# A change to a kernel

A Trainium2 kernel in raw Bass. Each change is traced through the code before it is run; then its result is given, and at the end why.

## The inputs

The reference program's inputs, by name, type and shape:

~~~text
x: float32 [32, 56, 128]
ctx_1024: float32 [32, 1500, 128]
mask_BxS2_bk0: bool [32, 1500]
L0_attn_in_proj_w: float32 [512, 128]
L0_attn_A_log: float32 [256, 16]
L0_attn_B_mat: float32 [256, 16]
L0_attn_C_mat: float32 [256, 16]
L0_attn_out_proj_w: float32 [128, 256]
L0_attn_ln_w: float32 [128]
L0_attn_ln_b: float32 [128]
L0_xattn_ln_x_g: float32 [128]
L0_xattn_ln_x_b: float32 [128]
L0_xattn_ln_l_g: float32 [128]
L0_xattn_ln_l_b: float32 [128]
L0_xattn_q_gamma: float32 [64]
L0_xattn_k_gamma: float32 [64]
L0_xattn_W_q: float32 [128, 128]
L0_xattn_W_kv: float32 [128, 256]
L0_xattn_W_out: float32 [128, 128]
L0_xattn_b_out: float32 [128]
L0_ffn_router_w: float32 [8, 128]
L0_ffn_w1: float32 [128, 1024]
L0_ffn_w2: float32 [1024, 128]
L1_attn_norm_scale: float32 [128]
L1_attn_in_proj_w: float32 [128, 512]
L1_attn_in_proj_b: float32 [512]
L1_attn_out_proj_w: float32 [256, 128]
L1_attn_out_proj_b: float32 [128]
L1_attn_dt_in_w: float32 [256, 64]
L1_attn_dt_in_b: float32 [64]
L1_attn_dt_out_w: float32 [64, 256]
L1_attn_dt_out_b: float32 [256]
L1_attn_b_proj_w: float32 [256, 16]
L1_attn_b_proj_b: float32 [16]
L1_attn_c_proj_w: float32 [256, 16]
L1_attn_c_proj_b: float32 [16]
L1_attn_conv_kernel: float32 [4, 256]
L1_attn_conv_bias: float32 [256]
L1_attn_a_log: float32 [256, 16]
L1_attn_d: float32 [256]
L1_attn_dt_bias: float32 [256]
L1_xattn_Wq: float32 [128, 128]
L1_xattn_bq: float32 [128]
L1_xattn_Wkv: float32 [128, 256]
L1_xattn_bkv: float32 [256]
L1_xattn_Wp: float32 [128, 128]
L1_xattn_bp: float32 [128]
L1_ffn_gate_weight: float32 [8, 128]
L1_ffn_e_score_correction_bias: float32 [8]
L1_ffn_gate_proj: float32 [8, 64, 128]
L1_ffn_up_proj: float32 [8, 64, 128]
L1_ffn_down_proj: float32 [8, 128, 64]
~~~

## The kernel

This version passes the check below. Parts that the changes do not touch are left out, as marked.

~~~python
from contextlib import ExitStack, contextmanager
from dataclasses import dataclass
import numpy as np
import concourse.bass as bass
from concourse import mybir
ALU = mybir.AluOpType
ACT = mybir.ActivationFunctionType
F32 = mybir.dt.float32
BF16 = mybir.dt.bfloat16
U8 = mybir.dt.uint8
AX = mybir.AxisListType.X
RMAX = bass.bass_isa.ReduceOp.max
P = 128
B, L, D = 32, 56, 128
T = B * L
T2 = 2 * L
NT = T // T2
NC = 4
CH = T // NC
BC = B // NC
TPC = NT // NC
INNER = 256
DS = 16
S2 = 1500
KP = 125
# ... lines 26 to 28 left out
E = 8
NEG = -(2.0 ** 100)
# ... lines 31 to 34 left out
        self.sem, self.base = sem, 0
# ... lines 36 to 40 left out
class Core:
# ... lines 42 to 46 left out
    def sb(self, name, shape, dt=F32):
        return self.ctx.enter_context(self.nc.sbuf_tensor(name, shape, dt))
    def sem(self, name):
        if self.lent is None:
            return self.ctx.enter_context(self.nc.semaphore(name))
        self.lent.append(self.nc.alloc_semaphore(name=name))
# ... lines 53 to 60 left out
        def sb(name, shape, dt=F32):
            return ctx.enter_context(core.nc.sbuf_tensor(f"{stage}_{name}", shape, dt))
# ... lines 63 to 67 left out
    core.lent = []
# ... lines 69 to 72 left out
    core.lent = None
# ... lines 74 to 76 left out
def over(ap, shape):
    return ap.broadcast_to(shape)
def stage_constants(core):
    nc = core.nc
    core.ident = core.sb("ident", [P, P])
    core.ident2 = core.sb("ident2", [P, P])
# ... lines 83 to 89 stand in the diff
    core.up, core.down = core.sb("w_up", [D, E, P]), core.sb("w_down", [P, E, D])
    core.route0, core.route1 = core.sb("w_route0", [D, E]), core.sb("w_route1", [D, E])
    core.route_bias = core.sb("w_route_bias", [T2, E])
    core.loaded0, core.loaded1 = core.sem("w_loaded0"), core.sem("w_loaded1")
# ... lines 94 to 123 left out
def mamba_weights(core, ctx):
    H2 = INNER // P
    sb, _ = ctx.enter_context(scope(core, "mw"))
# ... lines 127 to 133 stand in the diff
    for dst, src in ((m.col[:, :, :], d["L1_attn_channels"].rearrange("(h p) k -> p h k", p=P)),
                     (m.alog[:, :, :], d["L1_attn_a_log"].rearrange("(h p) s -> p h s", p=P)),
# ... lines 136 to 138 left out
                     (m.wdt_out[:, :], d["L1_attn_dt_out_w"]),
                     (m.dtb[:, :], d["L1_attn_dt_in_b"].rearrange("(p a) -> p a", a=1)),
# ... lines 141 to 148 stand in the diff
            sp.dma_start(m.bcb[at, :], d[f"L1_attn_{w}_proj_b"].rearrange("(p a) -> p a", a=1)).then_inc(m.loaded, 16)
@dataclass
# ... lines 151 to 160 left out
    sb, _ = ctx.enter_context(scope(core, "cw"))
    core.causal = CausalWeights(
        wqkv=sb("wqkv", [D, 3, D]), bqk=sb("bqk", [D, 2]), cT=sb("cT", [D, T]), wp=sb("wp", [P, D]), bv2=sb("bv2", [P, 2]),
        bp=sb("bp", [T2, D]), loaded=core.sem("cw_loaded"))
def load_causal(core, sp):
    d, w = core.dram, core.causal
    for dst, src in ((w.wqkv[:, 0, :], d["L1_xattn_Wq"]), (w.wqkv[:, 1:3, :], d["L1_xattn_Wkv"].rearrange("i (k o) -> i k o", k=2)),
                     (w.bqk[:, :], d["L1_xattn_bqk"]), (w.cT[:, :], d["ctx_headT"]),
                     (w.wp[:, :], d["L1_xattn_Wp_split"]),
                     (w.bv2[0:64, :], d["L1_xattn_bv_split"]), (w.bv2[64:P, :], d["L1_xattn_bv_split"]),
                     (w.bp[:, :], d["L1_xattn_bp"].partition_broadcast(T2))):
        sp.dma_start(dst, src).then_inc(w.loaded, 16)
def stage_norm(core, name, project=None, doubled=False, rms=False, gain=None, shift=None,
# ... lines 174 to 176 left out
        core.shared(s) for s in ("n_proj", "n_stats", "n_moments", "n_scales", "n_normed", "n_turned"))
    squared, roots = core.shared("n_squared"), core.shared("n_roots")
# ... lines 179 to 181 left out
        keep = core.x_tm if residual else sb("keep", [T2, NT, D])
# ... lines 183 to 224 left out
                def normalise(c):
                    tiles = slice(c * TPC, (c + 1) * TPC)
                    ve.wait_ge(roots.sem, roots(c + 1))
                    ve.reciprocal(rstd[:, tiles], std[:, tiles]).then_inc(scales.sem, 1)
                    ve.wait_ge(scales.sem, scales(c + 1))
                    for n in range(c * TPC, (c + 1) * TPC):
                        if rms:
                            last = ve.tensor_scalar(keep[:, n, :], value(n), rstd[:, n:n + 1], None, ALU.mult)
                        else:
                            last = ve.tensor_scalar(keep[:, n, :], value(n), mv[:, n, 0:1], rstd[:, n:n + 1], ALU.subtract, ALU.mult)
                    last.then_inc(normed.sem, 1)
# ... lines 236 to 280 left out
NG = INNER * DS // P
CPG = P // DS
RB = 32
TC = 4
NCH = L // TC
RC = 3
W = NG * B
def pair_of_chunks(c):
    other = NCH - 1 - c
    return slice(c, other + 1, other - c) if c < other else slice(c, other - 1 if other else None, other - c)
def stage_scan(core):
    nc, d = core.nc, core.dram
    with scope(core, "l0s") as (sb, psum):
        gT = sb("gT", [P, 2, T])
        wout = sb("wout", [P, 2, D])
        with scope(core, "l0r") as (sb2, psum2):
# ... lines 297 to 311 left out
            spread = sb2("spread", [P, RB])
# ... lines 313 to 316 left out
            NPU = 6
            pu = psum2("pu", [P, NPU, 512])
            py = psum2("py", [P, 512])
            pg = psum2("pg", [P, 512])
# ... lines 321 to 323 left out
            x_first, x_rest, loads_x, loads_w, loads_p, loads_late = (core.sem(f"l0r_load_{n}") for n in
                                                                    ("first", "rest", "x", "w", "p", "late"))
            half_way = NCH // 2
            WAVES = 4
# ... lines 328 to 332 left out
                return w // 2, 2 * (w % 2)
            def filling(n):
# ... lines 335 to 354 stand in the diff
                    sp.wait_ge(loads_late, 32)
                @block.gpsimd
                def _(pool):
                    pool.memset(core.ident[:, :], 0.0).then_inc(s["const"], 1)
                    pool.memset(core.eps_ln[:, :], LN_EPS).then_inc(s["const"], 1)
                    pool.wait_ge(s["const"], 1)
                    pool.affine_select(out=core.ident[:, :], in_=core.ident[:, :], compare_op=ALU.not_equal,
                                       fill=1.0, base=0, pattern=[[-1, P]], channel_multiplier=1).then_inc(s["built"], 1)
                    pool.wait_ge(s["spread"], 1)
# ... lines 364 to 376 left out
                    pool.tensor_tensor(shift[:, REST], mv[:, REST, 0], rstd[:, REST], ALU.mult).then_inc(s["shift"], 1)
                    pool.wait_ge(s["shift"], 1)
                    pool.tensor_scalar(shift[:, REST], shift[:, REST], -1.0, None, ALU.mult).then_inc(s["shift"], 1)
                    pool.wait_ge(s["mine"], 1)
                    pool.affine_select(out=mine[:, :], in_=mine[:, :], compare_op=ALU.is_ge, fill=0.0,
                                       base=0, pattern=[[-DS, CPG]], channel_multiplier=1).then_inc(s["mine"], 1)
                    pool.wait_ge(s["mine"], 3)
                    pool.affine_select(out=mine[:, :], in_=mine[:, :], compare_op=ALU.is_ge, fill=0.0,
                                       base=DS - 1, pattern=[[DS, CPG]], channel_multiplier=-1).then_inc(s["mine"], 1)
                    pool.wait_ge(s["mine"], 4)
                    pool.wait_ge(s["got"], 1)
                    for g in range(NG):
                        at = (g % (RB // CPG)) * CPG
                        last = pool.tensor_scalar(cexp[:, g, at:at + CPG], mine[:, :], cA[:, 0, g:g + 1], None, ALU.mult)
                    last.then_inc(s["cexp"], 1)
                @block.tensor
# ... lines 393 to 417 stand in the diff
                                for gl in range(4):
                                    n = c * FILLS + w * 4 + gl
                                    if j == 0 and n >= NPU:
                                        pe.wait_ge(*filling(n - NPU))
                                    rows = slice(gl * RB, (gl + 1) * RB)
# ... lines 423 to 427 left out
                    def sums(c):
                        pe.wait_ge(s["step"], scanned(c * TC + TC - 1))
                        if c == 0:
                            pe.wait_ge(s["cexp"], 1)
                        if c > half_way:
                            pe.wait_ge(s["y_gated"], 2 * (c - half_way))
# ... lines 434 to 437 left out
                        for half in range(2):
                            for j in range(4):
                                for gl in range(4):
# ... lines 441 to 443 left out
                                    last = pe.matmul(out, cexp[:, g, :], h, start=(c < half_way and j == 0),
                                                     stop=(j == 3 and (c < half_way or half == 1)))
                        last.then_inc(s["y_made"], 1)
# ... lines 447 to 475 stand in the diff
                        if k == 0:
                            act.wait_ge(s["const"], 2)
                        act.activation(rstd[:, tiles], mv[:, tiles, 1], ACT.Ln, bias=core.eps_ln[:, :]).then_inc(s["lnv"], 1)
                        act.wait_ge(s["lnv"], k + 1)
                        act.activation(rstd[:, tiles], rstd[:, tiles], ACT.Exp, scale=-0.5).then_inc(s["rstd"], 1)
                    def normalise(p):
                        act.wait_ge(s["shift"], 2)
                        for j in (p, NCH - 1 - p):
                            last = act.activation(xr[:, j, :], xr[:, j, :], ACT.Identity, bias=shift[:, j:j + 1], scale=rstd[:, j:j + 1])
                        last.then_inc(s["normed"], 1)
                    def take_turned(p):
# ... lines 487 to 500 stand in the diff
                            act.wait_ge(s["step"], scanned((c - RC + 1) * TC))
                        for w in range(WAVES):
                            half, j0 = wave(w)
                            for gl in range(4):
# ... lines 505 to 510 stand in the diff
                                               pu[:, n % NPU, :].rearrange("p (a x) -> p a x", x=2 * B),
                                               ACT.Copy).then_inc(s["filled"], 1)
                    root(0, pair_of_chunks(0))
                    take_turned(0)
# ... lines 515 to 542 stand in the diff
                        return u[:, c % RC, TC - 1 - i if r else i, r, :]
                    def statistics(k, tiles):
                        for j in tiles:
# ... lines 546 to 551 left out
                    def gated(c):
                        ve.wait_ge(s["y_made"], c + 1)
                        for half in range(2):
                            of = slice(half * 2 * TC * B, (half + 1) * 2 * TC * B)
# ... lines 556 to 560 left out
                    ve.tensor_reduce(spread[:, :], core.ident[:, :].rearrange("p (q c) -> p c q", q=P // RB), AX,
                                     ALU.add).then_inc(s["spread"], 1)
                    ve.wait_ge(x_first, 16 * TC)
# ... lines 564 to 568 left out
                    ve.wait_ge(x_rest, 16 * TC)
# ... lines 570 to 574 left out
                    for n in range(1, FILLS, 2):
                        half, j0 = wave(n // 4)
                        ve.wait_ge(s["u_made"], n + 1)
                        at = (half * (NG // 2) + n % 4 * 4 + j0) * B
                        ve.tensor_copy(u[:, 0, :, :, at:at + 2 * B].rearrange("p t r x -> p (t r) x"),
                                       pu[:, n % NPU, :].rearrange("p (a x) -> p a x", x=2 * B)).then_inc(s["filled_ve"], 1)
                    ve.wait_ge(s["filled_ve"], SHARED)
                    ve.wait_ge(s["got"], 4)
                    for c in range(NCH):
                        ve.wait_ge(s["filled"], (c + 1) * FILLS - SHARED)
                        if c == half_way:
                            ve.wait_ge(s["x_kept"], 2 * PAIRS)
                        for i in range(TC):
                            t = c * TC + i
                            for r in range(2):
                                if t:
                                    ve.wait_ge(s["step"], scanned(t - 1) + r - 1)
                                    prev = state(c, i - 1, r) if i else state(c - 1, TC - 1, r)
# ... lines 593 to 602 left out
        def project(pe, n, out):
            for h in range(2):
                last = pe.matmul(out, gT[:, h, n * T2:(n + 1) * T2], wout[:, h, :], start=False, stop=(h == 1))
            return last
        stage_norm(core, "l0p", project=project)
HB, DH = 2, 64
# ... lines 609 to 612 left out
LP = 64
# ... lines 614 to 622 left out
        wout = sb("wout", [HB * DH, D])
        bout = sb("bout", [T2, D])
# ... lines 625 to 634 left out
        def project(pe, n, out):
            return pe.matmul(out, aT[:, n * T2:(n + 1) * T2], wout[:, :], start=False, stop=True)
# ... lines 637 to 700 left out
                    def turn(c):
                        pe.wait_ge(s["unit"], c + 1)
                        for which in range(2):
                            if c:
                                pe.wait_ge(s[("keptq", "keptk")[which]], c)
                            for r in range(TPC):
                                last = pe.transpose(ps[:, 4 + which, r * P:(r + 1) * P],
                                                    qk[:, c * TPC + r, 2 * which:2 * which + 2, :].rearrange("p h d -> p (h d)"),
                                                    core.ident[:, :])
                            last.then_inc(s["turned"], 1)
# ... lines 711 to 766 left out
                    def root(c):
                        of = slice(c * TPC, (c + 1) * TPC)
                        act.wait_ge(s["ss"], c + 1)
                        act.activation(inv[:, of, :], ss[:, of, :], ACT.Sqrt, scale=1.0 / DH).then_inc(s["root"], 1)
                    def keep(c):
                        act.wait_ge(s["turned"], 2 * c + 2)
                        act.activation(kT[:, c * BC:(c + 1) * BC, :].rearrange("p b t -> p (b t)"), ps[:, 5, :],
                                       ACT.Copy).then_inc(s["keptk"], 1)
# ... lines 775 to 832 left out
                    def keep(c):
                        ve.wait_ge(s["turned"], 2 * c + 1)
                        ve.tensor_scalar(qT[:, c * BC:(c + 1) * BC, :].rearrange("p b t -> p (b t)"), ps[:, 4, :], gam[:, 0:1],
                                         None, ALU.mult).then_inc(s["keptq"], 1)
# ... lines 837 to 852 left out
def stage_context(core, sb, psum, mk, mv_ext, qw, latS, vl, att, negmask, onehot, xc, ctx_loads):
# ... lines 854 to 856 left out
    KS = KT // SUB
# ... lines 858 to 917 left out
            def normalise(n):
                b = n % 2
                pool.wait_ge(s["rstd"], n + 1)
                if n >= 2:
                    pool.wait_ge(s["xc_act"], n - 1)
                    pool.wait_ge(s["xc"], n - 1)
                pool.tensor_tensor(shift[:, b, :], total[:, b, :], rstd[:, b, :], ALU.mult).then_inc(s["shift"], 1)
                pool.wait_ge(s["shift"], 2 * n + 1)
                pool.tensor_scalar(shift[:, b, :], shift[:, b, :], -0.5, 1.0, ALU.mult, ALU.add).then_inc(s["shift"], 1)
                pool.wait_ge(s["shift"], 2 * n + 2)
                for t in range(KT - KA):
                    last = pool.tensor_scalar(context(n)[:, t, :], context(n)[:, t, :],
                                              rstd[:, b, t:t + 1], shift[:, b, t:t + 1], ALU.mult, ALU.add)
                last.then_inc(s["xc"], 1)
# ... lines 932 to 938 left out
                pool.tensor_tensor(apart[:, b, :], mean[:, :, 0], mean[:, :, 1], ALU.subtract).then_inc(s["spread"], 1)
                pool.tensor_tensor(total[:, b, :], mean[:, :, 0], mean[:, :, 1], ALU.add)
                pool.tensor_tensor(within[:, b, :], sums[:, :, 0], sums[:, :, 1], ALU.add).then_inc(s["spread"], 1)
                pool.wait_ge(s["spread"], 4 * n + 1)
                pool.tensor_tensor(apart[:, b, :], apart[:, b, :], apart[:, b, :], ALU.mult).then_inc(s["spread"], 1)
                pool.wait_ge(s["spread"], 4 * n + 3)
                pool.tensor_scalar(apart[:, b, :], apart[:, b, :], HALF / 2.0, None, ALU.mult).then_inc(s["spread"], 1)
# ... lines 946 to 1068 left out
            def normalise(n):
                act.wait_ge(s["shift"], 2 * n + 2)
                for t in range(KT - KA, KT):
                    last = act.activation(context(n)[:, t, :], context(n)[:, t, :], ACT.Identity,
                                          bias=shift[:, n % 2, t:t + 1], scale=rstd[:, n % 2, t:t + 1])
                last.then_inc(s["xc_act"], 1)
# ... lines 1075 to 1087 left out
            def turn(n, u):
                m = n * SUB + u
                if u == 0:
                    pe.wait_ge(s["xc"], n + 1)
                    pe.wait_ge(s["xc_act"], n + 1)
                if n:
                    pe.wait_ge(s["sq"], m - SUB + 1)
                for r in range(KS):
                    last = pe.transpose(pX[:, u, r * KP:(r + 1) * KP], context(n)[:, u * KS + r, :],
                                        core.ident[0:KP, 0:KP])
                last.then_inc(s["turned"], 1)
# ... lines 1099 to 1203 left out
def stage_weighed(core, name, products, openings, mixes, project, expert):
# ... lines 1205 to 1208 left out
    def place(n, half, r):
        if n == 0 and half == 0:
            return r
        turn = n + half
        return EH + E * (turn - 1) + (2 * r + half if turn < NT else r)
    with scope(core, name) as (sb, psum):
# ... lines 1215 to 1230 left out
        with nc.Block() as block:
# ... lines 1232 to 1235 left out
            def _(pool):
                pool.memset(earlier[:, :, :], 1.0).then_inc(s["built"], 1)
                pool.wait_ge(s["built"], 1)
                pool.affine_select(out=earlier[:, :, :], in_=earlier[:, :, :], compare_op=ALU.is_ge, fill=0.0,
# ... lines 1240 to 1245 stand in the diff
                pe.wait_ge(core.loaded0, LOADED0)
                for n in range(NT):
                    last = pe.matmul(pj[0:T2, 0, n * E:(n + 1) * E], core.xT[:, n * T2:(n + 1) * T2], core.route0[:, :],
                                     start=True, stop=True)
                last.then_inc(s["logits"], 1)
                for c in range(NC + LEAD):
# ... lines 1252 to 1255 left out
                    for m in range(max(c - LEAD, 0) * TPC * HALVES, max(c - LEAD + 1, 0) * TPC * HALVES):
# ... lines 1257 to 1259 left out
                        project(pe, c - LEAD, n, half, pj[0:T2, m % 4, :]).then_inc(s["projected"], 1)
            @block.scalar
            def _(act):
# ... lines 1263 to 1266 left out
                for c in range(NC + 1):
                    if c < NC:
                        tiles = slice(c * TPC, (c + 1) * TPC)
# ... lines 1270 to 1319 left out
def stage_experts0(core):
    nc, d = core.nc, core.dram
    NB = 4
    with scope(core, "f0") as (sb, psum):
# ... lines 1324 to 1348 left out
        def project(pe, c, n, half, out):
            if n % TPC == 0 and half == 0:
                pe.wait_ge(even, (c + 1) * E // 2)
                pe.wait_ge(odd, (c + 1) * E // 2)
            for r in range(E // 2):
                e = half * (E // 2) + r
                last = pe.matmul(out[:, r * D:(r + 1) * D], hidden[:, e, n * T2:(n + 1) * T2], w2[:, e, :], start=True, stop=True)
            return last
        stage_weighed(core, "f0r", products, squares, odd_squares, project,
                      lambda half, r: half * (E // 2) + r)
def split_exactly(ve, s, value, low, parts):
    for p, part in enumerate(parts):
        ve.tensor_copy(low, value).then_inc(s.sem, 1)
        ve.wait_ge(s.sem, s(1))
        ve.tensor_copy(part, low).then_inc(s.sem, 1)
        if p < 2:
            ve.tensor_tensor(value, value, low, ALU.subtract).then_inc(s.sem, 1)
        ve.wait_ge(s.sem, s(3 if p < 2 else 2))
        s.base += 3 if p < 2 else 2
def stage_experts1(core):
    nc, d = core.nc, core.dram
    PR = E // 2
# ... lines 1371 to 1377 stand in the diff
        hidden = sb("hidden", [P, PR, T])
        gate = sb("gate", [P, 2, CH])
# ... lines 1380 to 1389 left out
        low = sb("low", [T2, NT, E], BF16)
        split = sb("split", [T2, NT, 96])
# ... lines 1392 to 1397 left out
        pu = psum("pu", [P, 4, 512])
        py = psum("py", [P, NC, 512])
# ... lines 1400 to 1406 left out
        with nc.Block() as block:
# ... lines 1408 to 1491 left out
            def _(ve):
# ... lines 1493 to 1510 left out
                def scale_and_offset(c):
                    tiles = slice(c * TPC, (c + 1) * TPC)
                    ve.wait_ge(s["roots"], c + 1)
                    ve.reciprocal(rstd[:, tiles], std[:, tiles]).then_inc(s["scales"], 1)
# ... lines 1515 to 1529 left out
def stage_mamba(core):
    nc, d = core.nc, core.dram
    R = 64
    H2 = INNER // P
    with scope(core, "m") as (sb, psum):
        m = core.mamba
        col, alog, wout, bout = m.col, m.alog, m.wout, m.bout
# ... lines 1537 to 1543 stand in the diff
            scale, win, wdt_in, wdt_out, dtb, wbc, bcb = m.scale, m.win, m.wdt_in, m.wdt_out, m.dtb, m.wbc, m.bcb
            stage_norm(core, "min", rms=True, residual=False, gain=scale[:, 0:1], outT=by_batch(xnT),
                       ready=(core.mamba.loaded, MAMBA_LOADED))
            TP = L + 3
# ... lines 1548 to 1556 stand in the diff
            roots = sb2("roots", [P, 2])
            squares = (pre[:, :, :, :].rearrange("p h b t -> p (h b t)")[:, 0:H2 * T].rearrange("p (h t) -> p h t", h=H2),
                       sb2("square", [P, H2, T]))
            quadratics = [(a, b, squares[m]) for m, (a, _, b) in enumerate(factors)]
            centres = [c for _, c, _ in factors]
            with scope(core, "mip") as (_, psum2), nc.Block() as block:
                ps = psum2("ps", [P, 8, 512])
                def cols(c):
                    return slice(c * CH, (c + 1) * CH)
                @block.gpsimd
                def _(pool):
                    pool.wait_ge(core.mamba.loaded, MAMBA_LOADED)
                    pool.tensor_scalar(bout[:, :], bout[:, :], 0.5, None, ALU.mult).then_inc(s["bias"], 1)
                    pool.wait_ge(s["bias"], 1)
# ... lines 1571 to 1573 left out
                def _(pe):
                    def inner(c, h):
                        k = c * H2 + h
                        if k >= 4:
                            pe.wait_ge(s["ur"], k - 3)
                        pe.matmul(ps[:, k % 4, 0:CH], win[:, h * P:(h + 1) * P], xnT[:, cols(c)], start=True,
# ... lines 1580 to 1588 stand in the diff
                        if c == 0:
                            pe.wait_ge(s["ur"], H2 * NC)
                        if c >= 2:
                            pe.wait_ge(s["r"], c - 1)
                        for h in range(H2):
                            last = pe.matmul(ps[0:R, c % 2, 0:CH], wdt_in[:, h, :], u[:, h, cols(c)], start=(h == 0), stop=(h == 1))
                        last.then_inc(s["pr"], 1)
                    def rows_bc(c):
# ... lines 1597 to 1606 stand in the diff
                                pe.wait_ge(s["neg"], k - 1)
                            pe.matmul(ps[:, 6 + k % 2, 0:CH], wdt_out[:, h * P:(h + 1) * P], dtr[:, cols(c)], start=True,
                                      stop=True).then_inc(s["pd"], 1)
                    pe.wait_ge(core.mamba.loaded, MAMBA_LOADED)
                    for c in range(NC):
                        for h in range(H2):
                            inner(c, h)
# ... lines 1614 to 1627 stand in the diff
                    for k in range(H2 * NC):
                        c, h = k // H2, k % H2
# ... lines 1630 to 1663 stand in the diff
                    ve.memset(pre[:, :, :, 0:3], 0.0).then_inc(s["zero"], 1)
                    for m in range(2):
                        ve.memset(roots[:, m:m + 1], centres[m]).then_inc(s["zero"], 1)
# ... lines 1667 to 1679 stand in the diff
                        for h in range(H2):
                            k = c * H2 + h
                            ve.wait_ge(s["pd"], k + 1)
                            ve.wait_ge(s["u"], k + 1)
                            ve.tensor_scalar(e1[:, h, cols(c)], ps[:, 6 + k % 2, 0:CH], ubias[:, h:h + 1], 0.0,
                                             ALU.add, ALU.min).then_inc(s["neg"], 1)
                    def lowest(h):
                        ve.wait_ge(s["e"], (h + 1) * NC)
                        ve.tensor_scalar(e1[:, h, :], e1[:, h, :], DT_TOP, None, ALU.min).then_inc(s["low_e"], 1)
                    for c in range(NC):
                        convolve(c)
                    ve.wait_ge(s["zero"], 4)
# ... lines 1692 to 1695 left out
                    for h in range(H2):
# ... lines 1697 to 1723 stand in the diff
                    chain.base += 6
        gT = sb("gT", [P, H2, T])
# ... lines 1726 to 1877 left out
        def project(pe, n, out):
            for h in range(H2):
                last = pe.matmul(out, gT[:, h, n * T2:(n + 1) * T2], wout[:, h, :], start=False, stop=(h == H2 - 1))
            return last
# ... lines 1882 to 1895 left out
        ps = psum("ps", [P, 2, 512])
# ... lines 1897 to 1922 left out
LP = 64
# ... lines 1924 to 2069 left out
                    def turn(n):
                        pe.wait_ge(s["probs"], n + 1)
                        for g in range(2):
                            if n:
                                pe.wait_ge(s["pT"], 2 * n - 1 + g)
                            for t in range(4):
                                x = g * 4 + t
                                last = pe.transpose(pT2[:, g, t * P:(t + 1) * P],
                                                    sc[:, n % 3, 2 * x:2 * x + 2, :].rearrange("p h t -> p (h t)"), core.ident[:, :])
                            last.then_inc(s["turned"], 1)
# ... lines 2080 to 2157 left out
                            ve.tensor_tensor(bp[:, :], bp[:, :], pO[0:T2, 1, bias_at], ALU.add).then_inc(s["bias"], 1)
                        if k >= 3:
                            weigh(k - 3)
        def project(pe, n, out):
            return pe.matmul(out, aT[:, n * T2:(n + 1) * T2], wp[:, :], start=False, stop=True)
# ... lines 2163 to 2165 left out
        core = Core(nc, dram, out, ctx)
# ... lines 2167 to 2217 left out
    inputs = {k: np.asarray(v) for k, v in inputs.items()}
# ... lines 2219 to 2229 left out
~~~

## The check

Each version is built for the chip and then run in the instruction-level simulator with its race detector on. The run must end, and the outputs must be finite and agree with the reference within bounds. A version can fail by a data race, a semaphore race, a deadlock, NaN or inf, wrong values, a read of memory that it has not written, or a refusal by the build. The simulator fills memory that was never written with NaN and refuses most reads of bytes that still belong to an earlier tile.

## Change 1, to the kernel above

~~~diff
--- before.py
+++ after.py
@@ -83,7 +83,7 @@
     core.ones = core.sb("ones", [P, P])
     core.eps_ln = core.sb("eps_ln", [P, 1])
     core.eps_rms = core.sb("eps_rms", [P, 1])
-    core.selector = core.sb("selector", [96, 32, P], BF16)
+    core.selector = core.sb("selector", [P, 32, P], BF16)
     core.x_tm = core.sb("x_tm", [T2, NT, D])
     core.xT = core.sb("xT", [D, T])
 def expert_weights(core):
@@ -127,7 +127,7 @@
     core.mamba = MambaWeights(
         col=sb("col", [P, H2, 12]), alog=sb("alog", [P, H2, DS]), scale=sb("scale", [D, 1]), win=sb("win", [D, 2 * INNER]),
         wdt_in=sb("wdt_in", [P, H2, MAMBA_R]), wdt_out=sb("wdt_out", [MAMBA_R, INNER]), dtb=sb("dtb", [MAMBA_R, 1]),
-        wbc=sb("wbc", [P, H2, 96]), bcb=sb("bcb", [96, 1]), wout=sb("wout", [P, H2, D]), bout=sb("bout", [T2, D]),
+        wbc=sb("wbc", [P, H2, P]), bcb=sb("bcb", [P, 1]), wout=sb("wout", [P, H2, D]), bout=sb("bout", [T2, D]),
         loaded=core.sem("mw_loaded"))
 def load_mamba(core, sp, zeroed):
     d, m = core.dram, core.mamba
@@ -141,8 +141,8 @@
                      (m.wout[:, :, :], d["L1_attn_out_proj_w"].rearrange("(h p) o -> p h o", p=P)),
                      (m.bout[:, :], d["L1_attn_out_proj_b"].partition_broadcast(T2))):
         sp.dma_start(dst, src).then_inc(m.loaded, 16)
-    sp.wait_ge(zeroed, 1)
-    for p in range(3):
+    sp.wait_ge(zeroed, 2)
+    for p in (0, 2, 3):
         for k, w in enumerate(("b", "c")):
             at = slice(32 * p + DS * k, 32 * p + DS * (k + 1))
             sp.dma_start(m.wbc[:, :, at], d[f"L1_attn_{w}_proj_w"].rearrange("(h p) s -> p h s", p=P)).then_inc(m.loaded, 16)
@@ -335,20 +335,25 @@
                 return (s["filled_ve"], n // 2 + 1) if n < FILLS and n % 2 else (s["filled"], n // 2 + 1 if n < FILLS else n - SHARED + 1)
             PAIRS = NCH // 2
             REST = slice(1, NCH - 1)
+            def load_x(eng, tiles, sem):
+                for k in range(TC):
+                    src = d["x"].rearrange("b (j t) d -> t b j d", t=TC)[k]
+                    eng.dma_start(xr[k * B:(k + 1) * B, tiles, :], src[:, tiles, :]).then_inc(sem, 16)
+            kept = [("x", p) for p in range(RC + 1)]
+            for c in range(PAIRS):
+                kept.append(("gate", PAIRS - 1 - c))
+                if RC + 1 + c < PAIRS:
+                    kept.append(("x", RC + 1 + c))
+            def kept_at(what, p):
+                return kept.index((what, p)) + 1
             with nc.Block() as block:
                 @block.sync
                 def _(sp):
-                    def load_x(tiles, sem):
-                        for k in range(TC):
-                            src = d["x"].rearrange("b (j t) d -> t b j d", t=TC)[k]
-                            sp.dma_start(xr[k * B:(k + 1) * B, tiles, :], src[:, tiles, :]).then_inc(sem, 16)
                     sp.dma_start(bcol[:, :, :], d["L0_attn_B_mat"].rearrange("(h p) s -> p h s", p=P)).then_inc(loads_p, 16)
-                    load_x(pair_of_chunks(0), x_first)
-                    sp.dma_start(lnw[:, :], d["L0_attn_ln"]).then_inc(loads_w, 16)
-                    sp.dma_start(win[:, :], d["L0_attn_in_proj_wT"]).then_inc(loads_w, 16)
-                    load_x(REST, x_rest)
+                    load_x(sp, pair_of_chunks(0), x_first)
                     sp.dma_start(c_gp[:, 0, :], d["L0_attn_C_mat"].rearrange("(g i) s -> g (i s)", i=CPG)).then_inc(loads_x, 16)
                     sp.dma_start(c_gp[:, 1, :], d["L0_attn_A_log"].rearrange("(g i) s -> g (i s)", i=CPG)).then_inc(loads_x, 16)
+                    sp.wait_ge(x_first, 16 * TC)
                     sp.dma_start(wout[:, :, :], d["L0_attn_out_proj_wT"].rearrange("(h p) d -> p h d", p=P)).then_inc(loads_late, 16)
                     sp.dma_start(core.x_tm[:, :, :], d["x"].rearrange("b t d -> (b t) d")
                                  .rearrange("(n p) d -> p n d", p=T2)).then_inc(loads_late, 16)
@@ -393,25 +398,26 @@
                 def _(pe):
                     def turn(p):
                         pe.wait_ge(s["normed"], p + 1)
-                        if p:
-                            pe.wait_ge(s["xT"], p)
+                        if p > RC:
+                            pe.wait_ge(s["x_kept"], kept_at("gate", PAIRS + RC - p))
+                        elif p:
+                            pe.wait_ge(s["x_kept"], kept_at("x", p - 1))
                         for r in range(2):
-                            last = pe.transpose(py[:, r * P:(r + 1) * P], xr[:, p if r == 0 else NCH - 1 - p, :], core.ident[:, :])
+                            last = pe.transpose(pg[:, r * P:(r + 1) * P], xr[:, p if r == 0 else NCH - 1 - p, :], core.ident[:, :])
                         last.then_inc(s["xturned"], 1)
-                    def project(p, first):
-                        k = p if first == 0 else 2 * PAIRS - 1 - p
-                        if k:
-                            pe.wait_ge(s["x_kept"], k)
-                        if first == 0:
+                    def project(what, p):
+                        if what == "x":
                             pe.wait_ge(s["xT"], p + 1)
+                        else:
+                            pe.wait_ge(s["x_kept"], kept_at(what, p) - 1)
                         for h in range(2):
-                            at = (first + h) * P
+                            at = (h if what == "x" else 2 + h) * P
                             last = pe.matmul(pg[:, h * 2 * P:(h + 1) * 2 * P], win[:, at:at + P], xnT[:, pair_of_chunks(p), :],
                                              start=True, stop=True)
                         last.then_inc(s["x_made"], 1)
                     def inputs(c):
-                        if c < RC:
-                            pe.wait_ge(s["x_kept"], c + 1)
+                        if c < PAIRS:
+                            pe.wait_ge(s["x_kept"], kept_at("x", c))
                         for w in range(WAVES):
                             half, j0 = wave(w)
                             for j in range(2):
@@ -447,29 +453,32 @@
                     pe.wait_ge(s["built"], 1)
                     turn(0)
                     pe.wait_ge(loads_w, 32)
-                    project(0, 0)
+                    project("x", 0)
                     pe.wait_ge(loads_x, 32)
                     for k in range(2):
                         pe.transpose(pu[:, NPU - 1, k * NG:(k + 1) * NG], c_gp[:, k, :], core.ident[0:NG, 0:NG]).then_inc(s["turned"], 1)
                     pe.wait_ge(s["eb"], 1)
                     pe.wait_ge(s["got"], 2)
-                    inputs(0)
-                    for c in range(1, RC):
-                        turn(c)
-                        project(c, 0)
+                    for c in range(RC):
                         inputs(c)
-                    for p in range(RC, PAIRS):
-                        turn(p)
-                        project(p, 0)
-                    pe.wait_ge(s["xT"], PAIRS)
+                        turn(c + 1)
+                        project("x", c + 1)
                     for c in range(NCH):
                         if c < PAIRS:
-                            project(PAIRS - 1 - c, 2)
+                            project("gate", PAIRS - 1 - c)
                         sums(c)
+                        ahead = c + RC + 1
+                        if ahead < PAIRS:
+                            turn(ahead)
                         if c + RC < NCH:
                             inputs(c + RC)
+                        if ahead < PAIRS:
+                            project("x", ahead)
                 @block.scalar
                 def _(act):
+                    act.dma_start(lnw[:, :], d["L0_attn_ln"]).then_inc(loads_w, 16)
+                    act.dma_start(win[:, :], d["L0_attn_in_proj_wT"]).then_inc(loads_w, 16)
+                    load_x(act, REST, x_rest)
                     load_tables(nc, act, LN_EXP_TABLES)
                     def root(k, tiles):
                         act.wait_ge(s["moments"], k + 1)
@@ -487,14 +496,13 @@
                         act.wait_ge(s["xturned"], p + 1)
                         if p == 0:
                             act.wait_ge(loads_w, 32)
-                        act.activation(xnT[:, pair_of_chunks(p), :], py[:, 0:2 * P].rearrange("p (r x) -> p r x", r=2), ACT.Identity,
+                        act.activation(xnT[:, pair_of_chunks(p), :], pg[:, 0:2 * P].rearrange("p (r x) -> p r x", r=2), ACT.Identity,
                                        bias=lnw[:, 1:2], scale=lnw[:, 0:1]).then_inc(s["xT"], 1)
-                    def keep(p, first):
-                        k = p if first == 0 else 2 * PAIRS - 1 - p
-                        act.wait_ge(s["x_made"], k + 1)
-                        act.activation((xs if first == 0 else gate)[:, :, pair_of_chunks(p), :],
+                    def keep(what, p):
+                        act.wait_ge(s["x_made"], kept_at(what, p))
+                        act.activation((xs if what == "x" else gate)[:, :, pair_of_chunks(p), :],
                                        pg[:, :].rearrange("p (h r x) -> p h r x", h=2, r=2),
-                                       ACT.Copy if first == 0 else ACT.Silu).then_inc(s["x_kept"], 1)
+                                       ACT.Copy if what == "x" else ACT.Silu).then_inc(s["x_kept"], 1)
                     def fill(c):
                         if c >= RC:
                             act.wait_ge(s["y_made"], c - RC + 1)
@@ -505,6 +513,9 @@
                                 n = c * FILLS + w * 4 + gl
                                 if c == 0 and gl % 2:
                                     continue
+                                if c == 0 and w == WAVES // 2 and gl == 0:
+                                    root(1, REST)
+                                    normalise(1)
                                 act.wait_ge(s["u_made"], n + 1)
                                 at = (half * (NG // 2) + gl * 4 + j0) * B
                                 act.activation(u[:, c % RC, :, :, at:at + 2 * B].rearrange("p t r x -> p (t r) x"),
@@ -515,28 +526,30 @@
                     act.wait_ge(s["turned"], 2)
                     act.activation(cA[:, 0, :], pu[:, NPU - 1, 0:NG], ACT.Copy, scale=0.5).then_inc(s["got"], 1)
                     act.activation(cA[:, 1, :], pu[:, NPU - 1, NG:2 * NG], ACT.Exp).then_inc(s["got"], 1)
-                    keep(0, 0)
-                    root(1, REST)
-                    fill(0)
-                    for c in range(1, RC):
-                        normalise(c)
-                        take_turned(c)
-                        keep(c, 0)
+                    keep("x", 0)
+                    for c in range(RC):
                         fill(c)
-                    for p in range(RC, PAIRS):
-                        normalise(p)
-                        take_turned(p)
-                        keep(p, 0)
-                    act.activation(core.selector[:, :, :], over(spread[0:96, :].unsqueeze(2), [96, 32, P]), ACT.Copy)
+                        take_turned(c + 1)
+                        normalise(c + 2)
+                        keep("x", c + 1)
                     for c in range(NCH):
                         if c < PAIRS:
-                            keep(PAIRS - 1 - c, 2)
+                            keep("gate", PAIRS - 1 - c)
                         if c < half_way:
                             act.wait_ge(s["y_made"], c + 1)
                             act.activation(yT[:, :, pair_of_chunks(c), :],
                                            py[:, :].rearrange("p (h r x) -> p h r x", h=2, r=2), ACT.Copy).then_inc(s["y_taken"], 1)
+                        ahead = c + RC + 1
+                        if ahead < PAIRS:
+                            take_turned(ahead)
                         if c + RC < NCH:
                             fill(c + RC)
+                        if ahead < PAIRS:
+                            keep("x", ahead)
+                        if ahead + 1 < PAIRS:
+                            normalise(ahead + 1)
+                        if c == half_way:
+                            act.activation(core.selector[:, :, :], over(spread[0:P, :].unsqueeze(2), [P, 32, P]), ACT.Copy)
                 @block.vector
                 def _(ve):
                     def state(c, i, r):
@@ -1240,6 +1253,7 @@
                                    base=-1, pattern=[[1, E], [-1, E]], channel_multiplier=0).then_inc(s["built"], 1)
                 pool.wait_ge(s["built"], 2)
                 pool.memset(core.mamba.wbc[:, :, :], 0.0).then_inc(s["zeroed"], 1)
+                pool.memset(core.mamba.bcb[:, :], 0.0).then_inc(s["zeroed"], 1)
                 mixes(pool)
             @block.tensor
             def _(pe):
@@ -1371,7 +1385,7 @@
     HW = P // 2
     UNITS = NC * PR
     def both(r):
-        return core.selector[:, :, :].rearrange("k r m -> k (r m)")[:, r * P + HW:(r + 1) * P + HW]
+        return core.selector[0:96, :, :].rearrange("k r m -> k (r m)")[:, r * P + HW:(r + 1) * P + HW]
     with scope(core, "f1") as (sb, psum):
         parts = sb("parts", [96, T], BF16)
         wg, wu, wd = core.up[:, 0:PR], core.up[:, PR:E], core.down
@@ -1537,7 +1551,7 @@
         sz = sb("sz", [P, H2, T])
         u = sb("u", [P, H2, T])
         dt = sb("dt", [P, H2, T])
-        bc3 = sb("bc3", [96, T], BF16)
+        bc3 = sb("bc3", [P, T], BF16)
         BIAS_U, BIAS_Z, CONV_B, DT_B, DT_B2, SKIP, TAP = 0, 1, 2, 3, 4, 5, 6
         with scope(core, "mi") as (sb2, _):
             xnT = sb2("xnT", [D, T])
@@ -1548,9 +1562,9 @@
             pre = sb2("pre", [P, H2, B, TP])
             dtr = sb2("dtr", [R, T])
             ubias = sb2("ubias", [P, H2])
-            bc = sb2("bc", [96, T])
+            bc = sb2("bc", [P, T])
             e1 = sb2("e1", [P, H2, T])
-            names = "neg zero bias pu ur pz zr conv u pr r pd e low_e squares pbc bc split".split()
+            names = "neg zero bias pu ur pz zr conv u pr r pd e low_e squares pbc bc split high low".split()
             s = {n: core.sem(f"mi_{n}") for n in names}
             chain = core.shared("mi_chain")
             real_root, factors = log1p_factors(DT_TOP)
@@ -1580,9 +1594,9 @@
                                   stop=True).then_inc(s["pu"], 1)
                     def outer(c, h):
                         k = c * H2 + h
-                        if k >= 2:
-                            pe.wait_ge(s["zr"], k - 1)
-                        pe.matmul(ps[:, 4 + k % 2, 0:CH], win[:, (H2 + h) * P:(H2 + h + 1) * P], xnT[:, cols(c)], start=True,
+                        if k >= 4:
+                            pe.wait_ge(s["zr"], k - 3)
+                        pe.matmul(ps[:, 4 + k % 4, 0:CH], win[:, (H2 + h) * P:(H2 + h + 1) * P], xnT[:, cols(c)], start=True,
                                   stop=True).then_inc(s["pz"], 1)
                     def steps_in(c):
                         pe.wait_ge(s["u"], H2 * (c + 1))
@@ -1597,10 +1611,12 @@
                         if c >= 2:
                             pe.wait_ge(s["bc"], c - 1)
                         for h in range(H2):
-                            last = pe.matmul(ps[0:96, 2 + c % 2, 0:CH], wbc[:, h, :], u[:, h, cols(c)], start=(h == 0), stop=(h == 1))
+                            last = pe.matmul(ps[:, 2 + c % 2, 0:CH], wbc[:, h, :], u[:, h, cols(c)], start=(h == 0), stop=(h == 1))
                         last.then_inc(s["pbc"], 1)
                     def steps_out(c):
                         pe.wait_ge(s["r"], c + 1)
+                        if c == 0:
+                            pe.wait_ge(s["zr"], H2 * NC)
                         for h in range(H2):
                             k = c * H2 + h
                             if k >= 2:
@@ -1614,14 +1630,14 @@
                     for c in range(NC):
                         for h in range(H2):
                             outer(c, h)
+                    for c in range(NC):
                         steps_in(c)
-                        if c < 2:
-                            rows_bc(c)
                         if c:
                             steps_out(c - 1)
+                        if c < NC - 1:
+                            rows_bc(c)
                     steps_out(NC - 1)
-                    for c in range(2, NC):
-                        rows_bc(c)
+                    rows_bc(NC - 1)
                 @block.scalar
                 def _(act):
                     act.wait_ge(s["zero"], 3)
@@ -1630,34 +1646,56 @@
                         act.wait_ge(s["pu"], k + 1)
                         act.activation(pre[:, h, c * BC:(c + 1) * BC, 3:TP], ps[:, k % 4, 0:CH].rearrange("p (b t) -> p b t", t=L),
                                        ACT.Identity, bias=col[:, h, BIAS_U:BIAS_U + 1]).then_inc(s["ur"], 1)
-                    for c in range(NC):
+                    def gates(c):
                         for h in range(H2):
                             k = c * H2 + h
                             act.wait_ge(s["pz"], k + 1)
-                            act.activation(sz[:, h, cols(c)], ps[:, 4 + k % 2, 0:CH], ACT.Silu,
+                            act.activation(sz[:, h, cols(c)], ps[:, 4 + k % 4, 0:CH], ACT.Silu,
                                            bias=col[:, h, BIAS_Z:BIAS_Z + 1]).then_inc(s["zr"], 1)
+                    def inputs(c):
                         for h in range(H2):
-                            act.wait_ge(s["conv"], 4 * (c * H2 + h + 1))
+                            act.wait_ge(s["conv"], 8 * c + 7 + h)
                             act.activation(u[:, h, cols(c)], e1[:, h, cols(c)], ACT.Silu,
                                            bias=col[:, h, CONV_B:CONV_B + 1]).then_inc(s["u"], 1)
+                    def low_rank(c):
                         act.wait_ge(s["pr"], c + 1)
                         act.activation(dtr[:, cols(c)], ps[0:R, c % 2, 0:CH], ACT.Identity, bias=dtb[:, :]).then_inc(s["r"], 1)
-                    for c in range(2):
+                    def take_bc(c):
                         act.wait_ge(s["pbc"], c + 1)
-                        act.activation(bc[:, cols(c)], ps[0:96, 2 + c % 2, 0:CH], ACT.Tanh, bias=bcb[:, :]).then_inc(s["bc"], 1)
+                        act.activation(bc3[:, cols(c)], ps[:, 2 + c % 2, 0:CH], ACT.Tanh, bias=bcb[:, :]).then_inc(s["high"], 1)
+                        act.activation(bc[:, cols(c)], ps[:, 2 + c % 2, 0:CH], ACT.Tanh, bias=bcb[:, :]).then_inc(s["bc"], 1)
+                    gates(0)
+                    gates(1)
+                    inputs(0)
+                    gates(2)
+                    inputs(1)
+                    low_rank(0)
+                    gates(3)
+                    inputs(2)
+                    low_rank(1)
+                    take_bc(0)
+                    low_rank(2)
+                    inputs(3)
+                    take_bc(1)
+                    low_rank(3)
+                    take_bc(2)
                     for h in range(H2):
                         for c in range(NC):
                             act.wait_ge(s["neg"], H2 * c + h + 1)
                             act.activation(e1[:, h, cols(c)], e1[:, h, cols(c)], ACT.Exp).then_inc(s["e"], 1)
-                    for c in range(2, NC):
-                        act.wait_ge(s["pbc"], c + 1)
-                        act.activation(bc[:, cols(c)], ps[0:96, 2 + c % 2, 0:CH], ACT.Tanh, bias=bcb[:, :]).then_inc(s["bc"], 1)
-                    act.activation(alog[:, :, :], alog[:, :, :], ACT.Exp)
-                    for h in range(H2):
+                        if h == 0:
+                            take_bc(3)
+                    def squared(h):
                         act.wait_ge(s["low_e"], h + 1)
                         for m, (scale_of, _, out) in enumerate(quadratics):
                             act.activation(out[:, h, :], e1[:, h, :], ACT.Square, bias=roots[:, m:m + 1],
                                            scale=scale_of).then_inc(s["squares"], 1)
+                    squared(0)
+                    squared(1)
+                    act.activation(alog[:, :, :], alog[:, :, :], ACT.Exp)
+                    for part, rows in enumerate((slice(2 * RB, P), slice(3 * RB, P))):
+                        act.wait_ge(s["split"], part + 1)
+                        act.activation(bc3[rows, :], bc[rows, :], ACT.Copy).then_inc(s["low"], 1)
                 @block.vector
                 def _(ve):
                     ve.wait_ge(core.mamba.loaded, MAMBA_LOADED)
@@ -1667,13 +1705,14 @@
                     ve.tensor_tensor(ubias[:, :], col[:, :, DT_B], col[:, :, DT_B2], ALU.add).then_inc(s["zero"], 1)
                     def convolve(c):
                         out = [e1[:, h, cols(c)].rearrange("p (b t) -> p b t", t=L) for h in range(H2)]
-                        base, of = 4 * H2 * c, slice(c * BC, (c + 1) * BC)
+                        base, of = 8 * c, slice(c * BC, (c + 1) * BC)
                         ve.wait_ge(s["ur"], H2 * (c + 1))
                         for h in range(H2):
                             ve.tensor_scalar(out[h], pre[:, h, of, 0:L], col[:, h, TAP:TAP + 1], None,
                                              ALU.mult).then_inc(s["conv"], 1)
-                            for k in range(1, 4):
-                                ve.wait_ge(s["conv"], base + 4 * h + k)
+                        for k in range(1, 4):
+                            for h in range(H2):
+                                ve.wait_ge(s["conv"], base + 2 * k - 1 + h)
                                 ve.scalar_tensor_tensor(out[h], pre[:, h, of, k:k + L], col[:, h, TAP + k:TAP + k + 1], out[h],
                                                         ALU.mult, ALU.add).then_inc(s["conv"], 1)
                     def negative(c):
@@ -1697,27 +1736,19 @@
                         ve.wait_ge(s["low_e"], h + 1)
                         ve.scalar_tensor_tensor(dt[:, h, :], e1[:, h, :], real_root, e1[:, h, :], ALU.subtract,
                                                 ALU.mult).then_inc(chain.sem, 1)
-                    ve.wait_ge(s["bc"], NC)
-                    ve.tensor_copy(bc3[:, :], bc[:, :]).then_inc(s["split"], 1)
-                    ve.wait_ge(s["split"], 1)
-                    for q in (1, 2):
-                        one = slice(32 * q, 32 * q + 32)
-                        ve.tensor_tensor(bc[one, :], bc[one, :], bc3[one, :], ALU.subtract).then_inc(s["split"], 1)
                     for m, (_, rest, square) in enumerate(quadratics):
+                        rows = slice((2 + m) * RB, P)
+                        if m == 0:
+                            ve.wait_ge(s["high"], NC)
+                            ve.wait_ge(s["bc"], NC)
+                        else:
+                            ve.wait_ge(s["low"], 1)
+                        ve.tensor_tensor(bc[rows, :], bc[rows, :], bc3[rows, :], ALU.subtract).then_inc(s["split"], 1)
                         for h in range(H2):
                             ve.wait_ge(s["squares"], 2 * h + m + 1)
                             ve.wait_ge(chain.sem, chain(2 * m + h + 1))
                             ve.scalar_tensor_tensor(dt[:, h, :], square[:, h, :], rest, dt[:, h, :], ALU.add,
                                                     ALU.mult).then_inc(chain.sem, 1)
-                        ve.wait_ge(s["split"], 3 if m == 0 else 6)
-                        if m == 0:
-                            for q in (1, 2):
-                                one = slice(32 * q, 32 * q + 32)
-                                ve.tensor_copy(bc3[one, :], bc[one, :]).then_inc(s["split"], 1)
-                            ve.wait_ge(s["split"], 5)
-                            ve.tensor_tensor(bc[64:96, :], bc[64:96, :], bc3[64:96, :], ALU.subtract).then_inc(s["split"], 1)
-                        else:
-                            ve.tensor_copy(bc3[64:96, :], bc[64:96, :])
                     for h in range(H2):
                         ve.wait_ge(chain.sem, chain(5 + h))
                         ve.tensor_scalar(dt[:, h, :], dt[:, h, :], -0.001, -0.1, ALU.min, ALU.max)
~~~

### Trace

1. The diff, hunk by hunk.
   - `core.selector` goes from 96 to P partitions.
   - `wbc` becomes [P, H2, P] and `bcb` [P, 1].
   - `load_mamba` waits for `zeroed` 2 and fills column groups 0, 2 and 3.
   - Scan, loads: `load_x` takes an engine. `lnw`, `win` and the REST tiles move to the Activation queue, and SP waits for `x_first`. The list `kept` and `kept_at` are new.
   - Scan, tensor: transposes move from `py` to `pg`; `turn`, `project` and `inputs` have new waits and a new order.
   - Scan, scalar: `take_turned`, `keep`, `fill` and the main loop follow the new order, and the selector is built at c == 7.
   - Experts 0: a second memset increments `zeroed`. Experts 1: `both` slices rows 0:96.
   - Mamba: `bc3` and `bc` get P rows. `outer` uses banks 4 to 7. The order of gates, inputs, low rank and B/C work changes, the convolution interleaves h, and the three-part split moves partly to ScalarE.

2. Shapes. The selector's row is 32·128·2 = 8192 bytes before and after, since partitions do not change row size. `wbc` grows by 2·32·4 = 256 bytes; the full total cannot be formed from the printed lines. `spread[0:P, :]` covers all 128 rows, written by the `tensor_reduce` into `spread[:, :]`.

3. `zeroed`. Is every padding byte written? GpSimd memsets all of `wbc` and `bcb`, each with one increment, and SP waits for 2, so both memsets complete before the DMAs. There are still three groups times four DMAs: `b` and `c`, each into `wbc` and `bcb`. Columns 32 to 63 stay zero, so those rows give tanh(0) = 0. Closed by `sp.wait_ge(zeroed, 2)`.

4. Scan loads. Activation starts `lnw` and `win` on `loads_w` (32 in all) and four REST DMAs on `x_rest` (64). VectorE waits for `x_rest` 16·TC, and the tensor and scalar queues wait for `loads_w` 32. `x_first` still receives 64. The full counts are waited for, so the move between queues closes.

5. The list by hand: NCH = 14, PAIRS = 7, RC = 3. `kept` is x0, x1, x2, x3, gate6, x4, gate5, x5, gate4, x6, gate3, gate2, gate1, gate0, at positions 1 to 14. The PE loops give the same order: x0 at the start, x1 to x3 in the RC loop, then gate 6−c and x c+4 per trip. ScalarE's `keep` calls match it.

6. Is bank `pg` reused safely? `turn(1)` waits for `x_kept` 1, `turn(3)` for 3. Each `project("x", p)` waits for `xT` p+1, after ScalarE has read the transpose. Gate6 waits for `x_kept` 4. `turn(4)` waits for `kept_at("gate", 6)` = 5, and `turn(6)` for gate4 = 9. Each writer follows the previous reader, so no bank conflict arises.

7. Can the order lock? `normalise(1)` runs inside `fill(0)` at w == 2, `normalise(2)` at c = 0, then 3 and 4; in the main loop 5 and 6 follow at c = 0 and 1. `turn(p)` needs `normed` p+1, which is there each time. `root(1, REST)` needs the REST moments, which VectorE produces before its `pu` copies. The printed lines show no cycle. VectorE's wait for `x_kept` 14 at c = 7 is met by gate0 at c = 6.

8. Operands of each projection. Both kinds read `xnT[:, pair_of_chunks(p), :]`. The only printed writer is `act.activation(xnT[:, pair_of_chunks(p), :], pg[:, 0:2 * P]...` in `take_turned(p)`. For x, the wait for `xT` p+1 covers it. Is it covered for gates?

9. At c = 0 PE issues `project("gate", PAIRS - 1 - c)`, that is gate 6, which reads chunks 6 and 7. By then `turn` has run for 0 to 3 only, and `take_turned` has written chunks 0 to 3 and 10 to 13. `turn(ahead)` gives pair 4 at c = 0, 5 at c = 1 and 6 at c = 2, each after that trip's gate. The gate's wait is `kept_at("gate", 6) - 1` = 4, which says x0 to x3 were kept and nothing about pair 6.

10. Could a fast ScalarE supply it anyway? `take_turned(6)` waits for `xturned` 7, which PE raises only in `turn(6)`, two trips later on the same queue. The Trainium skill's TensorE page states that MATMULs start and complete in program order. So the gate 6 matmul reads pair 6 before it is written on every schedule.

11. The rest of the gates: gate5 at c = 1 reads pair 5, which is turned only later in that trip, after the gate. Gate4 at c = 2 reads pair 4, written at c = 0, and is sound. The removed code had the line `pe.wait_ge(s["xT"], PAIRS)` and ran all seven turns before the gates; that guarantee left with it. Gates 6 and 5 are never recomputed.

12. Is it also a race? ScalarE's later write of pair 6 comes after `keep("gate", 6)`, which waits for `x_made` 5, raised by the reading matmul. So read and write are ordered, the wrong way round. The allocation of `xnT` is left out. No printed line other than `take_turned` writes it, and this is the stage that builds `core.ident`, so the bytes show no earlier writer. The simulator holds NaN there; it would pass through Silu into `gate` and the output.

13. Mamba banks: `outer` k ≥ 4 waits for `zr` k−3, matching four banks. `steps_out(0)` waits for `zr` 8 before it takes banks 6 and 7. `steps_in` uses 0 and 1 after `ur` 8. ScalarE reaches `gates(3)` with `low_rank(0)` needing only `steps_in(0)`. No cycle shows.

14. Convolution counts: for chunk c, tap k of half h waits for 8c + 2k − 1 + h, exactly the previous tap of that half; the last tap of h is 8c + 7 + h, which `inputs` waits for. Closed.

15. Split: VectorE subtracts rows 64:128 after `high` and `bc` reach 4. ScalarE then writes those rows of `bc3` (`low` 1), VectorE subtracts rows 96:128, and ScalarE copies after `split` 2. High, middle and low land in groups 0, 2 and 3, with zero in group 1. The selector has a one at p % 32, so the sums agree.

16. Weighing: the later stages close. The gate projections of pairs 6 and 5 read `xnT` before its only writer, in the first main-loop trips, on every schedule. The forecast is a failure by reading memory never written, whose visible sign is NaN in the gate.

Verdict before the run: it reads memory that it has not written, or goes out of bounds (chance of passing: 4 in 100).

### Result

The version read memory that it had not written, or went out of bounds.

~~~text
RuntimeError: Attempt to read data for sbuf tensor l0r_xnT (id: 21) accessed memory that's uninitialized
~~~

## Trying a fix

Steps 9 to 11 found it: the tensor `l0r_xnT` in the message is the `xnT` that gates 6 and 5 read early. Gate `c` on trip `c` reads a pair already turned; `kept`, `turn` and both loops must agree on that order.

~~~diff
--- before.py
+++ after.py
@@ -342,5 +342,5 @@
             kept = [("x", p) for p in range(RC + 1)]
             for c in range(PAIRS):
-                kept.append(("gate", PAIRS - 1 - c))
+                kept.append(("gate", c))
                 if RC + 1 + c < PAIRS:
                     kept.append(("x", RC + 1 + c))
@@ -400,5 +400,5 @@
                         pe.wait_ge(s["normed"], p + 1)
                         if p > RC:
-                            pe.wait_ge(s["x_kept"], kept_at("gate", PAIRS + RC - p))
+                            pe.wait_ge(s["x_kept"], kept_at("gate", p - RC - 1))
                         elif p:
                             pe.wait_ge(s["x_kept"], kept_at("x", p - 1))
@@ -466,5 +466,5 @@
                     for c in range(NCH):
                         if c < PAIRS:
-                            project("gate", PAIRS - 1 - c)
+                            project("gate", c)
                         sums(c)
                         ahead = c + RC + 1
@@ -535,5 +535,5 @@
                     for c in range(NCH):
                         if c < PAIRS:
-                            keep("gate", PAIRS - 1 - c)
+                            keep("gate", c)
                         if c < half_way:
                             act.wait_ge(s["y_made"], c + 1)
~~~

Pairs 0 to 3 are turned before the main loop, and pairs 4, 5 and 6 on trips 0, 1 and 2, ahead of gates 4, 5 and 6. Positions in `kept` and the total of 14 stay, and VectorE waits for all 14 at `half_way`. No space is added. The remaining risk is a left-out reader that relies on the old gate order, or a later fault in the mamba stage that the first one hid. Chance of passing: 85 in 100.

The patched version passed the check.

The run bears out the cause: the refusal is gone and the whole check passes; the patched version was not run on a chip. The patch cures the fault, since each gate now reads its pair after the writer by program order and by the counts in `kept`. It adds no wait and gives up only the descending gate order. The four lines were tested together, so none is proven alone.

## Why change 1 failed

The rule comes from the check: the simulator refuses most reads of bytes that nothing has written, this matmul's among them. A wait protects a read only if the count it asks for cannot be reached before the write of that same index has completed.

Before the change all seven turns and `pe.wait_ge(s["xT"], PAIRS)` stood ahead of the gates, so their descending order was harmless. On a chip the gate would be computed from stale bytes (not run): the order is in the code.

The trace in hindsight. The forecast was right, and by the real cause: steps 9 and 10 decided it, with the order of trips and the wait value 4.

Two statements are false, by one mistake. Step 12 lets NaN pass "through Silu into `gate` and the output", and step 16 gives the "visible sign" as "NaN in the gate"; the run stopped at the refused read, before any value reached `gate`.

Recounted and sound: the 14 places of step 5, `turn(6)` at c = 2, gate 5 at c = 1, and the convolution counts of step 14. The message settles the doubt of step 12 about an earlier writer of `xnT`. Step 7 on the REST moments partly rests on left-out lines; the passing run of the patched version shows no lock there. That run also bears out the closings of steps 13 to 15 in the simulator.

To carry over. When a producer loop is merged into its consumer loop and a wait for all producers is dropped, list for each trip which index is read and which have been written. A consumer that runs in descending order beside an ascending producer can reach the last indices before they are written.
